# A change to a kernel

A Trainium2 kernel in raw Bass. Each change is traced through the code before it is run; then its result is given, and at the end why.

## The inputs

From the reference program:

~~~python
kernel_name = 'mk_flamingo_gated_d2_seqx_r8_1b9f37'
~~~

The reference program's inputs, by name, type and shape:

~~~text
x: float32 [16, 128, 256]
ctx_1024: float32 [16, 128, 128]
mask_BxS2_bf1: bool [16, 128]
g_xattn: float32 [2]
g_ffn: float32 [2]
L0_xattn_Wq: float32 [256, 2048]
L0_xattn_Wk: float32 [128, 2048]
L0_xattn_Wv: float32 [128, 2048]
L0_xattn_Wo: float32 [2048, 256]
L0_xattn_gq: float32 [128]
L0_xattn_gk: float32 [128]
L0_ffn_gate_W_packed: int32 [2048, 128]
L0_ffn_gate_scales: float32 [2048, 8]
L0_ffn_up_W_packed: int32 [2048, 128]
L0_ffn_up_scales: float32 [2048, 8]
L0_ffn_down_W_packed: int32 [256, 1024]
L0_ffn_down_scales: float32 [256, 64]
L1_xattn_Wq: float32 [256, 2048]
L1_xattn_Wk: float32 [128, 1024]
L1_xattn_Wv: float32 [128, 1024]
L1_xattn_Wo: float32 [2048, 256]
L1_ffn_W_router: float32 [8, 256]
L1_ffn_W_sgate: float32 [1, 256]
L1_ffn_Ws_gate_up: float32 [256, 1408]
L1_ffn_Ws_down: float32 [704, 256]
L1_ffn_We_gate_up: float32 [8, 256, 352]
L1_ffn_We_down: float32 [8, 176, 256]
~~~

## The kernel

This version passes the check below. Parts that the changes do not touch are left out, as marked.

~~~python
from contextlib import ExitStack
import concourse.bass as bass
from concourse import mybir
F32 = mybir.dt.float32
F32R = mybir.dt.float32r
I32 = mybir.dt.int32
U8 = mybir.dt.uint8
F8 = mybir.dt.float8e3
ALU = mybir.AluOpType
ACT = mybir.ActivationFunctionType
AX = mybir.AxisListType
P = 128
B = 16
D = 256
KD = D // P
H = 16
GB = 4
G = B // GB
# ... lines 19 to 24 left out
I_SH, I_MOE, E = 704, 176, 8
# ... lines 26 to 34 left out
        self.gates = self.sb("gates", [P, 4])
        self.half = self.sb("half", [P, 16])
        self.bn, self.mv, self.rstd = self.sb("bn", [P, GB, 6]), self.sb("mv", [P, 7, GB]), self.sb("rstd", [P, GB])
        self.bank = [ctx.enter_context(nc.psum_tensor(f"bank{i}", [P, N], F32)) for i in range(8)]
        self.sems = []
        self.x_loaded = self.sem("x_loaded_first"), self.sem("x_loaded_rest")
    def sem(self, name):
        self.sems.append(self.nc.alloc_semaphore(name))
        return self.sems[-1]
# ... lines 44 to 53 left out
def three_pass(nc, out, w, x, start, stop):
    nc.tensor.matmul(out, w[0], x[0], start=start, stop=False)
    nc.tensor.matmul(out, w[0], x[1], start=False, stop=False)
    return nc.tensor.matmul(out, w[1], x[0], start=False, stop=stop)
class TokenNorm:
    def __init__(self, nc, core, name):
        self.nc, self.core = nc, core
# ... lines 61 to 113 left out
        def sem(name):
            return core.sem(f"{name}_p{layer}")
# ... lines 116 to 277 left out
def quad_order(layer, j):
# ... lines 279 to 287 left out
    only = {"LNA": 2, "LNB": 2, "X": 3, "CT": 2, "CN": NQ - 1, "OUT": NQ, "E": NQ}
    order = []
# ... lines 290 to 319 left out
    last = [s for j in range(1, NQ) for s in quad_order(layer, j)
            if s[0] not in NEXT and not (j == NQ - 1 and s[0] in PROJ) and s[2] < NQ]
    last += [("LNF", 0, NQ)] + each(NQ, "W") + [("OUT", 0, NQ), ("E", 0, NQ), ("E", 1, NQ)]
    return {"start": start, "body": body, "last": last}
def attention(nc, core, layer, w, a, gate_up, norm, norm_after, packed):
    L = layer
    ctx_dram = a["ctx_1024"]
    with ExitStack() as ctx:
# ... lines 328 to 332 left out
        def sem(name):
            if name not in sems:
                sems[name] = core.sem(f"{name}_a{L}")
            return sems[name]
# ... lines 337 to 362 left out
        out_t = core.bank[0:2]
# ... lines 364 to 379 left out
        released = {"X": sem("x_split"), "CT": sem("ct_split"), "K": sem("k_copied"), "KT": sem("kt_copied"),
                    "Q": sem("q_tok_copied" if L == 0 else "q_copied"), "QT": sem("q_copied"), "E": sem("x_updated")}
        orders = orders_of(L)
        rings = {}
        for part, order in orders.items():
# ... lines 385 to 396 left out
        with nc.Block() as block:
# ... lines 398 to 515 left out
            def _(act):
                def step(part, g, name, i, j):
# ... lines 518 to 531 left out
                    elif name == "QTc":
                        nc.scalar.activation(q[:, (j + 1) % 2, :, i * P:(i + 1) * P], bank[:, :].rearrange("p (h t) -> p h t", t=P),
                                             ACT.Copy).then_inc(sem("q_copied"), 1)
                    elif name == "Qc":
                        nc.scalar.activation(q[:, (j + 1) % 2, i, :], bank[:, :], ACT.Copy).then_inc(sem("q_copied"), 1)
# ... lines 537 to 547 left out
                    elif name == "Th":
                        act.wait_ge(sem("t_filled"), nth(4, m, i))
                        nc.scalar.activation(pt[0][:, :], t_bank[:, :], ACT.Copy).then_inc(sem("pt_hi_ready"), 1)
                    elif name == "Ch":
                        act.wait_ge(sem("c_filled"), nth(4, m, i))
                        nc.scalar.activation(flat(pc[0][:, j % 2, i, :, :]), c_bank[:, :], ACT.Copy).then_inc(sem("pc_hi_ready"), 1)
                    elif name == "OUT":
                        act.wait_ge(sem("w_done"), g * H + H)
                        for e in range(KD):
                            nc.scalar.activation(out_sb[:, e, :], out_t[e][:, :], ACT.Copy).then_inc(sem("out_read"), 1)
                    elif name == "CN":
# ... lines 559 to 564 left out
                        nc.scalar.activation(flat(cn[0][:, :, :]), flat(src[:, :, :]), ACT.Copy).then_inc(sem("cn_hi_ready"), 1)
# ... lines 566 to 569 left out
            def _(dve):
                def step(part, g, name, i, j):
# ... lines 572 to 576 left out
                    elif name == "LNA":
                        if L == 0:
                            dve.wait_ge(core.x_loaded[part != "start"], 16 if part == "start" else 16 * (G - 1))
# ... lines 580 to 630 left out
                    elif name == "CN":
                        if L == 1:
                            dve.wait_ge(sem("ctx_loaded"), m * 16 + 16)
                            mask = w["mask_col"][:, bass.ds(m * GB, GB)].unsqueeze(2).to_broadcast([P, GB, P])
                            nc.vector.tensor_tensor(cm[:, :, :], ctx_raw[:, :, :], mask, ALU.mult).then_inc(sem("ctx_masked"), 1)
# ... lines 636 to 639 left out
                    elif name == "E":
                        dve.wait_ge(filled[name], nth(2, m, i))
                        here = flat(core.x[:, bass.ds(g * GB + 2 * i, 2), :])
                        nc.vector.scalar_tensor_tensor(out=here, in0=bank[:, :], scalar=core.gates[:, L:L + 1], in1=here,
                                                       op0=ALU.mult, op1=ALU.add).then_inc(sem("x_updated"), 1)
# ... lines 645 to 649 left out
            def _(pool):
                def step(part, g, name, i, j):
# ... lines 652 to 656 left out
                    elif name == "Rp":
                        pool.wait_ge(sem("rden_ready"), nth(4, m, i))
                        scale = rden[:, i % 2, :].unsqueeze(2).to_broadcast([P, QH, P])
                        nc.gpsimd.tensor_tensor(probs[:, i % 2, :, :], probs[:, i % 2, :, :], scale, ALU.mult).then_inc(sem("probs_scaled"), 1)
# ... lines 661 to 664 left out
                    elif name == "KH":
# ... lines 666 to 668 left out
                        nc.gpsimd.tensor_tensor(keys, keys, scale, ALU.mult).then_inc(sem("kh_ready"), 1)
# ... lines 670 to 676 left out
        core = Core(nc, whole)
# ... lines 678 to 743 left out
def feed_forward(nc, core, layer, a, out_dram, gate_up, early, norm, packed):
# ... lines 745 to 747 left out
    with ExitStack() as ctx:
# ... lines 749 to 753 left out
        def sem(name):
            if name not in sems:
                sems[name] = core.sem(f"{name}_f{L}")
            return sems[name]
# ... lines 758 to 783 left out
        if L == 1:
# ... lines 785 to 790 left out
            sums, rsums = sb("sums", [P, GB, 2]), sb("rsums", [P, GB, 2])
# ... lines 792 to 794 left out
        out_t, misc, g_bank, u_bank = core.bank[0:2], core.bank[2:4], core.bank[4:6], core.bank[6:8]
# ... lines 796 to 799 left out
        def steps(*words, groups=0):
            return [(word.split()[0], int(word.split()[1]), groups) for word in words]
# ... lines 802 to 804 left out
        def group_order(first_tile, finish, prepare, split):
            rest = ["FLUSH 0"] + [f"D {i}" for i in range(NT - LAG, NT)], ["OUT 0"]
            order = []
# ... lines 808 to 823 left out
        orders = {"start": start, "body": group_order(0, True, True, False), "last": group_order(0, True, False, False)}
# ... lines 825 to 827 left out
        released = {n: sem(f"{n.lower()}_released") for n in filled}
        rings = {}
        for part, order in orders.items():
# ... lines 831 to 847 left out
        with nc.Block() as block:
# ... lines 849 to 853 left out
            if L == 1:
                @block.sync
                def _(sp):
# ... lines 857 to 870 left out
                    with sp.Fori(0, G) as g:
                        sp.wait_ge(released["E"], g * 2 + 2)
                        sp.dma_start(out_dram[bass.ds(g * GB, GB)].rearrange("b s d -> s b d"),
                                     core.x[:, bass.ds(g * GB, GB), :]).then_inc(sem("stored"), 16)
                    sp.wait_ge(sem("stored"), 16 * G)
            @block.tensor
            def _(pe):
                def bank_free(part, g, step):
                    ring, slots = rings[part]
                    k = ring.index(step)
                    if k >= 2 or part != "start":
                        before, gb = (ring, g) if k >= 2 else (rings["body"][0], g - 1)
                        n, i, groups = before[k - 2]
                        pe.wait_ge(released[n], nth(per[n], gb + groups, i))
                    return misc[slots[step]]
                def step(part, g, name, i, groups):
# ... lines 887 to 894 left out
                    elif name == "GU":
                        if i == 0:
                            pe.wait_ge(released["X"], 2 * m + 2)
                        if L == 1 and part == "start" and i % 2 == 0:
                            pe.wait_ge(sem("gate_up_split"), i + 2)
                        if L == 0 and part == "start":
                            pe.wait_ge(released["DG"], i + 1)
# ... lines 902 to 920 left out
                    elif name == "F":
                        if part == "start" and i == 0:
                            pe.wait_ge(sem("owner_made"), 5)
                        if i == 0:
                            pe.wait_ge(released["FT"], m + 1)
                        last = nc.tensor.matmul(bank[:, :], w["owner"][:, i * P:(i + 1) * P], ft[:, bass.ds(m * N, N)], start=True, stop=True)
                    elif name == "D":
# ... lines 928 to 930 left out
                        if L == 0 and part == "start":
                            pe.wait_ge(released["DD"], i + 1)
# ... lines 933 to 946 left out
                    elif name == "RT":
                        if part == "start":
                            pe.wait_ge(released["SR"], 1)
                        pe.wait_ge(released["X"], 2 * m + 2)
# ... lines 951 to 953 left out
                    elif name == "RTT":
                        pe.wait_ge(released["RT"], m + 1)
# ... lines 956 to 967 left out
            def _(act):
                def gate_up_hi(i):
# ... lines 970 to 973 left out
                    for name in ("gate", "up"):
                        nc.scalar.activation(w[name][0][:, :, cols], w_raw[name][:, :, cols], ACT.Copy).then_inc(sem("gate_up_hi"), 1)
                def down_hi(i):
# ... lines 977 to 979 left out
                    nc.scalar.activation(w["down"][0][:, tiles, :], w_raw["down"][:, tiles, :], ACT.Copy).then_inc(sem("down_hi"), 1)
                def split_hi(m, i):
                    act.wait_ge(released["F"] if L == 1 else sem("up_read"), m * NT + i + 1)
                    nc.scalar.activation(hs[0][:, i % (LAG + 1), :], hid[:, i % 2, :], ACT.Copy).then_inc(sem("h_hi_ready"), 1)
                def step(part, g, name, i, groups):
                    m = g + groups
                    bank = misc[rings[part][1][(name, i, groups)]] if name in per else None
                    if name == "X":
                        act.wait_ge(filled[name], nth(2, m, i))
                        nc.scalar.activation(xt_of(0, i, m), bank[:, :], ACT.Copy).then_inc(sem("x_hi_ready"), 1)
                    elif name == "DG":
                        act.wait_ge(filled["DG"], i + 1)
                        nc.scalar.activation(gu[0][:, :, :, i * P:(i + 1) * P], bank[:, :].rearrange("p (s k n) -> p s k n", s=2, k=KD),
                                             ACT.Copy).then_inc(sem("dg_hi_ready"), 1)
                    elif name == "DD":
                        act.wait_ge(filled["DD"], i + 1)
                        nc.scalar.activation(w["down"][0][:, i, :], bank[:, 0:D], ACT.Copy).then_inc(sem("dd_hi_ready"), 1)
# ... lines 997 to 1000 left out
                    elif name == "SR":
                        act.wait_ge(filled["SR"], 1)
                        nc.scalar.activation(flat(w["router"][0][:, :, :]), bank[:, 0:D], ACT.Copy).then_inc(sem("router_hi"), 1)
# ... lines 1004 to 1010 left out
                    elif name == "OUT":
                        act.wait_ge(sem("down_done"), m * NT + NT)
                        for e in range(KD):
                            nc.scalar.activation(out_sb[:, e, :], out_t[e][:, :], ACT.Copy).then_inc(sem("out_read"), 1)
                    elif name == "RT":
                        act.wait_ge(filled["RT"], m + 1)
                        nc.scalar.activation(logit_t[:, :], bank[:, :], ACT.Copy).then_inc(released["RT"], 1)
# ... lines 1018 to 1020 left out
                    elif name == "TOP":
# ... lines 1022 to 1024 left out
                        nc.scalar.activation(w["factors"][:, :, 0:NF].bitcast(F32R), factor[:, :, :], ACT.Copy).then_inc(sem("factor_hi_ready"), 1)
                    elif name == "FT":
                        act.wait_ge(filled["FT"], m + 1)
                        nc.scalar.activation(ft[:, bass.ds(m * N, N)], bank[:, :], ACT.Copy).then_inc(released["FT"], 1)
# ... lines 1029 to 1031 left out
            def _(dve):
                CHAIN = 11
                def router_factors(name, m, bank):
                    steps = [{"RTT": 0, "SM": 1, "TOP": 6}[name]]
                    def chained(ins):
                        steps[0] += 1
                        ins.then_inc(sem("router_step"), 1)
                        dve.wait_ge(sem("router_step"), m * CHAIN + steps[0])
                    if name == "RTT":
                        nc.vector.tensor_copy(logit[:, :, :], bank[:, :].rearrange("p (b r) -> p b r", r=P)[:, :, 0:NF]).then_inc(released["RTT"], 1)
                        dve.wait_ge(released["RTT"], m + 1)
# ... lines 1043 to 1083 left out
                def step(part, g, name, i, groups):
# ... lines 1085 to 1090 left out
                    elif name == "X":
                        dve.wait_ge(sem("x_hi_ready"), nth(2, m, i))
                        nc.vector.tensor_tensor(xt_of(1, i, m), bank[:, :], f32(xt_of(0, i, m)),
                                                ALU.subtract).then_inc(released["X"], 1)
                    elif name == "SC":
# ... lines 1096 to 1099 left out
                        nc.vector.tensor_scalar(packed.scale[:, :, 2, :].rearrange("p t (e c) -> p t e c", e=KD),
                                                packed.scale_raw[:, 2 * P:3 * P].rearrange("p (e t c) -> p t e c", e=KD, c=4),
                                                4.0, None, ALU.mult).then_inc(sem("scaled"), 1)
# ... lines 1103 to 1112 left out
                    elif name == "DG":
                        dve.wait_ge(sem("dg_hi_ready"), i + 1)
                        hi, lo = (v[:, :, :, i * P:(i + 1) * P] for v in gu)
                        nc.vector.tensor_tensor(lo, bank[:, :].rearrange("p (s k n) -> p s k n", s=2, k=KD), f32(hi),
                                                ALU.subtract).then_inc(released["DG"], 1)
                    elif name == "DD":
                        dve.wait_ge(sem("dd_hi_ready"), i + 1)
                        hi, lo = (v[:, i, :] for v in w["down"])
                        nc.vector.tensor_tensor(lo, bank[:, 0:D], f32(hi), ALU.subtract).then_inc(released["DD"], 1)
# ... lines 1122 to 1125 left out
                    elif name == "SR":
                        dve.wait_ge(sem("router_hi"), 1)
                        nc.vector.tensor_tensor(flat(w["router"][1][:, :, :]), bank[:, 0:D], f32(flat(w["router"][0][:, :, :])),
                                                ALU.subtract).then_inc(released["SR"], 1)
                    elif name == "A":
                        wait_past(dve, sem("h_ready"), m * NT + max(i - 1, 0))
                        dve.wait_ge(sem("gate_read"), m * NT + i + 1)
                        nc.vector.tensor_tensor(hid[:, i % 2, :], act_g[:, i % 2, :], u_bank[i % 2][:, :], ALU.mult).then_inc(sem("up_read"), 1)
                        if i:
                            split_lo(m, i - 1)
                    elif name == "AF":
                        dve.wait_ge(filled["F"], m * NT + i + 1)
                        dve.wait_ge(sem("up_read"), m * NT + i + 1)
                        nc.vector.tensor_tensor(hid[:, i % 2, :], hid[:, i % 2, :], misc[rings[part][1][("F", i, 0)]][:, :],
                                                ALU.mult).then_inc(released["F"], 1)
# ... lines 1141 to 1148 left out
                    elif name == "E":
                        dve.wait_ge(filled[name], nth(2, m, i))
                        here = flat(core.x[:, bass.ds(m * GB + 2 * i, 2), :])
                        nc.vector.scalar_tensor_tensor(out=here, in0=bank[:, :], scalar=core.gates[:, 2 + L:3 + L], in1=here,
                                                       op0=ALU.mult, op1=ALU.add).then_inc(released[name], 1)
# ... lines 1154 to 1174 left out
            def _(pool):
                def step(part, g, name, i, groups):
# ... lines 1177 to 1179 left out
                    elif name == "VA":
# ... lines 1181 to 1185 left out
                        for nib in range(2):
                            pool.wait_ge(sem("placed"), 2 * i + nib + 1)
                            quarter = codes[:, i % 2, nib, :].bitcast(F8).rearrange("p (b e n) -> p b e n", e=16, n=4)[:, :, :, 3]
                            nc.gpsimd.tensor_tensor(value[:, i % 2, :].rearrange("p (b e n) -> p b e n", e=16, n=2)[:, :, :, nib], quarter, scale,
                                                    ALU.mult).then_inc(sem("value_ready"), 1)
# ... lines 1191 to 1199 left out
TILES = (2 * B * P + E * (P - 1)) // P
PAY = D + 2
SLOTS = 6
EI = I_MOE // 2
TOGETHER = 3
def routed_feed_forward(nc, core, a, out_dram, gate_up, norm):
    with ExitStack() as ctx:
# ... lines 1207 to 1211 left out
        def sem(name):
            if name not in sems:
                sems[name] = core.sem(f"{name}_f1")
            return sems[name]
        (ws_raw, ws_lo), (we_raw, we_lo) = gate_up[0]
        ds_raw, ds_lo = core.two_views("w_ds", [P, SLOTS, D], ctx)
# ... lines 1218 to 1224 left out
        xt = pair("xt", [P, G, KD * N])
# ... lines 1226 to 1228 left out
        before, ones = sb("before", [P, P], F32R), sb("ones", [P, P], F32R)
        NF = E + 1
        logit, shifted, expd = sb("logit", [P, GB, NF]), sb("shifted", [P, GB, NF]), sb("expd", [P, GB, NF])
        lmax, sums, rsums = sb("lmax", [P, GB]), sb("sums", [P, GB, 2]), sb("rsums", [P, GB, 2])
# ... lines 1233 to 1236 left out
        row_of, gate_w, gate_s = sb("row_of", [P, 2, B], I32), sb("gate_w", [P, 2, B]), sb("gate_s", [P, B])
        base, lane, pad_row = sb("base", [P, G + 1, E]), sb("lane", [P, 1]), sb("pad_row", [P, E], I32)
# ... lines 1239 to 1246 left out
        lo_space = xt_space + 4 * G * KD * N
        xs_raw = at("xs_raw", xt_space, [P, 3, PAY])
        y_sb = at("y_sb", xt_space + 4 * 3 * PAY + 8, [P, 3, D])
# ... lines 1250 to 1253 left out
        ht = [at(f"ht_{n}", lo_space + 4096 + 2048 * k, [P, 2, 2 * P], F32R) for k, n in enumerate(("hi", "lo"))]
        past = at("past", lo_space, [P, 40, E])
        de_flat = [v[:, :, :, :].rearrange("p c e d -> p c (e d)") for v in de]
        prod = nc.alloc_sbuf_tensor_at("prod_f1", [P, 2, 3, GB * E], F32, offset=(nc.sbuf_base + 31) // 32 * 32)
        assert (nc.sbuf_base + 31) // 32 * 32 + 768 <= nc.sbuf_usable_end
        pay_space = xt_space - (4 * B * PAY + 31) // 32 * 32
        y_tok = at("y_tok", pay_space, [P, 2, GB, 2 * D])
        rows_in = nc.dram_tensor("rows_in", (E * REGION, PAY), F32, kind="Internal").ap()
# ... lines 1262 to 1285 stand in the diff
            extras.setdefault(10 + e, []).append(f"SX {e}")
        def steps(*words):
            return [(w.split()[0], *(int(n) for n in w.split()[1:])) for w in words]
        def finish(m):
            return steps(f"FL {m}", f"D {m} 4", f"D {m} 5")
# ... lines 1291 to 1302 stand in the diff
            return out + steps(*extras.get(s, []))
# ... lines 1304 to 1320 stand in the diff
            nth[s] = sum(t[0] == s[0] for t in nth)
        filled = {n: sem(f"{n.lower()}_filled") for n in ("X", "SR", "RT", "RK", "E", "XT")}
        released = {n: sem(f"{n.lower()}_released") for n in filled}
        def bank_of(step):
            return misc[ring.index(step) % 2]
        def xt_of(part, k, m):
            return xt[part][:, m, k * N:(k + 1) * N]
        with nc.Block() as block:
            @block.sync
            def _(sp):
# ... lines 1331 to 1337 left out
                for c in range(2):
                    sp.dma_start(de_raw[0:EI, c, :, :], a["L1_ffn_We_down"][:, c * EI:(c + 1) * EI, :].rearrange("e p d -> p e d")).then_inc(sem("de_loaded"), 16)
                sp.wait_ge(sem("table_ready"), 1)
                sp.wait_ge(sem("rows_sent"), 16 * (2 * B + E))
                for j in range(TILES):
                    if j % TOGETHER == 0:
                        _, rows = nc.values_load_multi_w_load_instructions(
                            row_i[0:1, j:min(j + TOGETHER, TILES)], [mybir.EngineType.SP], min_val=0, max_val=E * REGION - P,
                            skip_runtime_bounds_check_because="the table holds rows of the experts' regions")
                    row = rows[j % TOGETHER]
                    if j >= 3:
                        sp.wait_ge(filled["XT"], j - 2)
                        sp.wait_ge(sem("dest_ready"), j - 2)
                    sp.dma_start(xs_raw[:, j % 3, :], rows_in[bass.ds(row, P), :]).then_inc(sem(f"xs_loaded{j % 3}"), 16)
                for k in range(3):
                    sp.wait_ge(sem(f"y_sent{k}"), 16 * len(range(k, TILES, 3)))
                for m in range(2):
                    sp.dma_start(y_tok[:, m, :, :], by_token[:, m * GB:(m + 1) * GB, :]).then_inc(sem(f"y_back{m}"), 16)
                for m in range(2, G):
                    sp.wait_ge(sem("combined"), m - 1)
                    sp.dma_start(y_tok[:, m % 2, :, :], by_token[:, m * GB:(m + 1) * GB, :]).then_inc(sem(f"y_back{m % 2}"), 16)
                for m in range(G):
                    sp.wait_ge(sem("combined"), m + 1)
                    if m == G - 1:
                        sp.wait_ge(released["E"], 2 * G)
                    sp.dma_start(out_dram[m * GB:(m + 1) * GB].rearrange("b s d -> s b d"),
                                 core.x[:, m * GB:(m + 1) * GB, :]).then_inc(sem("stored"), 16)
                sp.wait_ge(sem("stored"), 16 * G)
            @block.tensor
            def _(pe):
                def ring_bank(step):
                    k = ring.index(step)
                    if k >= 2:
                        old = ring[k - 2]
                        pe.wait_ge(released[old[0]], nth[old] + 1)
                    return misc[k % 2]
                experts = []
                for step in order:
# ... lines 1376 to 1384 left out
                    elif name == "SR":
# ... lines 1386 to 1388 left out
                        last.then_inc(filled["SR"], 1)
                    elif name == "RT":
                        m, = arg
                        if m == 0:
                            pe.wait_ge(released["SR"], 1)
                        pe.wait_ge(released["X"], 2 * m + 2)
                        for b in range(GB):
                            for k in range(KD):
                                last = three_pass(nc, bank[:, b * 16:(b + 1) * 16], [xt_of(p, k, m)[:, b * P:(b + 1) * P] for p in range(2)],
                                                  [r[:, k, :] for r in router], k == 0, k == KD - 1)
                        last.then_inc(filled["RT"], 1)
                    elif name == "RK":
# ... lines 1401 to 1409 left out
                        last.then_inc(filled["RK"], 1)
                    elif name == "GU":
                        s, = arg
                        m, i = divmod(s, SLOTS)
                        if i == 0:
                            pe.wait_ge(released["X"], 2 * m + 2)
                        if m == 0:
                            pe.wait_ge(sem("ws_split"), i + 1)
# ... lines 1418 to 1423 stand in the diff
                            cols = slice(half * I_SH + i * P, half * I_SH + i * P + width(i))
                            for k in range(KD):
                                last = three_pass(nc, banks[s % 2][0:width(i), :], [v[:, k, cols] for v in ws], [xt_of(p, k, m) for p in range(2)],
                                                  k == 0, k == KD - 1)
                        last.then_inc(sem("up_filled"), 1)
                    elif name == "D":
                        m, i = arg
                        s = m * SLOTS + i
                        pe.wait_ge(sem("h_ready"), s + 1)
                        if m == 0:
# ... lines 1434 to 1441 stand in the diff
                        last.then_inc(sem("down_done"), 1)
                    elif name == "E":
                        m, half = arg
                        pe.wait_ge(sem("out_freed"), 2 * m + 2)
                        for t in range(2):
                            for e in range(KD):
# ... lines 1448 to 1450 left out
                    elif name == "XT":
# ... lines 1452 to 1455 left out
                        last.then_inc(filled["XT"], 1)
                    elif name == "GE":
                        j, = arg
                        if j % TOGETHER == 0:
                            if j == 0:
                                pe.wait_ge(sem("table_ready"), 1)
                            _, values = nc.values_load_multi_w_load_instructions(
                                expert_i[0:1, j:min(j + TOGETHER, TILES)], [mybir.EngineType.PE], min_val=0, max_val=E - 1,
                                skip_runtime_bounds_check_because="the table holds counts of experts, at most E - 1")
                            experts.extend(values)
                        pe.wait_ge(released["XT"], j + 1)
                        if j == 0:
                            pe.wait_ge(sem("we_split"), E)
                        if j < 2:
                            pe.wait_ge(sem("gate_freed"), AHEAD)
                            pe.wait_ge(sem("up_freed"), AHEAD)
                        else:
                            pe.wait_ge(sem("e_hid_ready"), j - 1)
                        for k in range(KD):
                            last = three_pass(nc, g_bank[j % 2][:, 0:2 * I_MOE], [v[:, j % 2, k * P:(k + 1) * P] for v in xs],
                                              [v[:, k, bass.ds(experts[j] * (2 * I_MOE), 2 * I_MOE)] for v in we], k == 0, k == KD - 1)
                        last.then_inc(sem("ge_filled"), 1)
                    elif name == "HT":
# ... lines 1479 to 1485 stand in the diff
                    elif name == "DN":
                        j, = arg
# ... lines 1488 to 1499 stand in the diff
            def _(act):
                def split_hi(s):
                    r = width(s % SLOTS)
                    act.wait_ge(sem("up_freed"), s + 1)
                    nc.scalar.activation(hs[0][0:r, s % 3, :], hid[0:r, s % 2, :], ACT.Copy).then_inc(sem("h_hi_ready"), 1)
                for step in order:
                    name, arg = step[0], step[1:]
                    bank = bank_of(step) if step in ring else None
                    if name == "X":
                        m, k = arg
                        act.wait_ge(filled["X"], nth[step] + 1)
                        nc.scalar.activation(xt_of(0, k, m), bank[:, :], ACT.Copy).then_inc(sem("x_hi_ready"), 1)
                    elif name == "SH":
# ... lines 1513 to 1515 left out
                        for half in range(2):
                            cols = slice(half * I_SH + i * P, half * I_SH + i * P + width(i))
                            nc.scalar.activation(ws[0][:, :, cols], ws_raw[:, :, cols], ACT.Copy).then_inc(sem("ws_hi"), 1)
                    elif name == "SD":
# ... lines 1520 to 1522 left out
                        nc.scalar.activation(ds[0][0:width(i), i, :], ds_raw[0:width(i), i, :], ACT.Copy).then_inc(sem("ds_hi"), 1)
                    elif name == "SE":
                        e, = arg
                        cols = slice(e * 2 * I_MOE, (e + 1) * 2 * I_MOE)
                        nc.scalar.activation(we[0][:, :, cols], we_raw[:, :, cols], ACT.Copy).then_inc(sem("we_hi"), 1)
                    elif name == "SX":
# ... lines 1529 to 1531 left out
                        nc.scalar.activation(de[0][0:EI, :, e, :], de_raw[0:EI, :, e, :], ACT.Copy).then_inc(sem("de_hi"), 1)
                    elif name == "SR":
                        act.wait_ge(filled["SR"], 1)
                        nc.scalar.activation(flat(router[0][:, :, :]), bank[:, 0:32], ACT.Copy).then_inc(sem("router_hi"), 1)
                    elif name == "A":
                        s, = arg
                        r = width(s % SLOTS)
                        act.wait_ge(sem("up_filled"), s + 1)
                        nc.scalar.activation(act_g[0:r, s % 2, :], g_bank[s % 2][0:r, :], ACT.Silu).then_inc(sem("gate_freed"), 1)
                        if s % SLOTS:
                            split_hi(s - 1)
                    elif name == "FL":
                        m, = arg
                        split_hi(m * SLOTS + SLOTS - 1)
                    elif name == "OUT":
                        m, = arg
                        act.wait_ge(sem("down_done"), (m + 1) * SLOTS)
                        for e in range(KD):
                            nc.scalar.activation(out_sb[:, e, :], out_t[e][:, :], ACT.Copy).then_inc(sem("out_freed"), 1)
                    elif name == "RL":
# ... lines 1552 to 1554 left out
                    elif name == "XT":
                        j, = arg
                        act.wait_ge(filled["XT"], j + 1)
                        if j >= 2:
                            act.wait_ge(sem("ge_filled"), j - 1)
                        nc.scalar.activation(xs[0][:, j % 2, :], bank[:, 0:KD * P], ACT.Copy).then_inc(sem("xs_hi_ready"), 1)
# ... lines 1561 to 1566 left out
                    elif name == "HT":
                        j, = arg
                        act.wait_ge(sem("ht_filled"), j + 1)
                        if j >= 2:
                            act.wait_ge(sem("dn_filled"), j - 1)
                        nc.scalar.activation(ht[0][0:EI, j % 2, :], u_bank[j % 2][0:EI, 0:2 * P], ACT.Copy).then_inc(sem("ht_hi_ready"), 1)
                    elif name == "DN":
                        j, = arg
# ... lines 1575 to 1581 stand in the diff
                def chained(ins):
                    count[0] += 1
                    ins.then_inc(sem("router_step"), 1)
                    dve.wait_ge(sem("router_step"), count[0])
                def split_lo(s):
                    r = width(s % SLOTS)
                    dve.wait_ge(sem("h_hi_ready"), s + 1)
                    nc.vector.tensor_tensor(hs[1][0:r, s % 3, :], hid[0:r, s % 2, :], f32(hs[0][0:r, s % 3, :]), ALU.subtract).then_inc(sem("h_ready"), 1)
                def probabilities():
                    chained(nc.vector.tensor_reduce(sums[:, :, 0:1], expd[:, :, 1:NF], AX.X, ALU.add))
                    chained(nc.vector.tensor_scalar(sums[:, :, 1:2], expd[:, :, 0:1], 1.0, None, ALU.add))
                    chained(nc.vector.reciprocal(rsums[:, :, :], sums[:, :, :]))
                    chained(nc.vector.tensor_tensor(facts[:, 1, :, :], expd[:, :, 1:NF], rsums[:, :, 0:1].to_broadcast([P, GB, E]), ALU.mult))
                def ranks():
# ... lines 1596 to 1600 left out
                    chained(nc.vector.tensor_tensor(ties[:, :, :, :], ties[:, :, :, :], tri[:, :, :].unsqueeze(1).to_broadcast([P, GB, E, E]), ALU.mult))
                    chained(nc.vector.tensor_tensor(above[:, :, :, :], above[:, :, :, :], ties[:, :, :, :], ALU.add))
                    chained(nc.vector.tensor_reduce(rank[:, :, :], above[:, :, :, :], AX.X, ALU.add))
                def places(m, bank):
                    placed = bank[:, 0:GB * E].rearrange("p (b e) -> p b e", e=E)
                    nc.vector.tensor_tensor(facts[:, 0, :, :], placed, base[:, m:m + 1, :].to_broadcast([P, GB, E]), ALU.add)
                    nc.vector.tensor_tensor(base[:, m + 1, :], base[:, m, :], bank[:, 64:64 + E], ALU.add).then_inc(released["RK"], 1)
                    dve.wait_ge(released["RK"], m + 1)
                    chained(nc.vector.tensor_tensor(prod[:, :, :, :], chosen[:, :, :, :].rearrange("p r b e -> p r (b e)").unsqueeze(2).to_broadcast([P, 2, 3, GB * E]),
                                                    facts[:, :, :, :].rearrange("p q b e -> p q (b e)").unsqueeze(1).to_broadcast([P, 2, 3, GB * E]), ALU.mult))
# ... lines 1611 to 1614 left out
                    nc.vector.tensor_scalar(gate_w[:, :, own], picked[:, :, 1, :], core.gates[:, 3:4], None, ALU.mult)
                    nc.vector.tensor_copy(pay[:, own, D + 1:D + 2], picked[:, 0, 2, :].unsqueeze(2)).then_inc(sem("places_ready"), 1)
                def table():
                    dve.wait_ge(sem("up_filled"), 2 * SLOTS)
# ... lines 1619 to 1622 left out
                    nc.vector.tensor_scalar(pad_row[:, :], base[:, G, :], lane[:, 0:1], None, ALU.add)
                    chained(nc.vector.tensor_tensor(n, base[:, G, :], base[:, 0, :], ALU.subtract))
# ... lines 1625 to 1627 left out
                    chained(nc.vector.tensor_tensor(mine, tri[:, :, :], nt.unsqueeze(1).to_broadcast([P, E, E]), ALU.mult))
# ... lines 1629 to 1643 left out
                for step in order:
# ... lines 1645 to 1648 left out
                    elif name == "LNB":
                        m, = arg
                        norm.normalise(dve, m, pay[:, m * GB:(m + 1) * GB, 0:D], sem("xn_ready"))
                    elif name == "X":
                        m, k = arg
                        dve.wait_ge(sem("x_hi_ready"), nth[step] + 1)
                        nc.vector.tensor_tensor(xt_of(1, k, m), bank[:, :], f32(xt_of(0, k, m)), ALU.subtract).then_inc(released["X"], 1)
                    elif name == "SH":
# ... lines 1657 to 1662 left out
                    elif name == "SD":
# ... lines 1664 to 1667 left out
                    elif name == "SR":
                        dve.wait_ge(sem("router_hi"), 1)
                        nc.vector.tensor_tensor(flat(router[1][:, :, :]), bank[:, 0:32], f32(flat(router[0][:, :, :])), ALU.subtract).then_inc(released["SR"], 1)
                    elif name == "A":
                        s, = arg
                        r = width(s % SLOTS)
# ... lines 1674 to 1676 left out
                        nc.vector.tensor_tensor(hid[0:r, s % 2, :], act_g[0:r, s % 2, :], u_bank[s % 2][0:r, :], ALU.mult).then_inc(sem("up_freed"), 1)
                        if s % SLOTS:
                            split_lo(s - 1)
                    elif name == "FL":
                        m, = arg
                        split_lo(m * SLOTS + SLOTS - 1)
                    elif name == "E":
                        m, half = arg
                        dve.wait_ge(filled["E"], nth[step] + 1)
                        for t in range(2):
                            b = m * GB + 2 * half + t
                            last = nc.vector.scalar_tensor_tensor(out=core.x[:, b, :], in0=bank[:, t * D:(t + 1) * D], scalar=gate_s[:, b:b + 1],
                                                                  in1=core.x[:, b, :], op0=ALU.mult, op1=ALU.add)
                        last.then_inc(released["E"], 1)
                    elif name == "RL":
                        m, = arg
                        dve.wait_ge(filled["RT"], m + 1)
                        nc.vector.tensor_copy(logit[:, :, :], bank_of(("RT", m))[:, 0:64].rearrange("p (b r) -> p b r", r=16)[:, :, 0:NF]).then_inc(released["RT"], 1)
                        dve.wait_ge(released["RT"], m + 1)
                        chained(nc.vector.tensor_reduce(lmax[:, :], logit[:, :, 1:NF], AX.X, ALU.max))
                        nc.vector.tensor_scalar(shifted[:, :, 0:1], logit[:, :, 0:1], -1.0, None, ALU.mult)
                        nc.vector.tensor_tensor(shifted[:, :, 1:NF], logit[:, :, 1:NF], lmax[:, :].unsqueeze(2).to_broadcast([P, GB, E]),
                                                ALU.subtract).then_inc(sem("shifted_ready"), 1)
# ... lines 1700 to 1709 stand in the diff
                        if m:
                            dve.wait_ge(filled["RK"], m)
                        nc.vector.tensor_scalar(member[:, :], flat(rank[:, :, :]), 2.0, None, ALU.is_lt).then_inc(sem("member_ready"), 1)
                    elif name == "RK":
                        m, = arg
                        if m == 0:
                            dve.wait_ge(sem("counted"), 6)
                        dve.wait_ge(filled["RK"], m + 1)
                        places(m, bank)
                    elif name == "TB":
                        table()
                    elif name == "XT":
# ... lines 1722 to 1726 left out
                        nc.vector.tensor_tensor(xs[1][:, j % 2, :], bank[:, 0:KD * P], f32(xs[0][:, j % 2, :]), ALU.subtract).then_inc(released["XT"], 1)
                        dve.wait_ge(sem("goal_ready"), j + 1)
                        nc.vector.tensor_tensor(dest[:, j:j + 1], goal[:, j:j + 1], spill[:, j:j + 1], ALU.min).then_inc(sem("dest_ready"), 1)
                    elif name == "GE":
# ... lines 1731 to 1734 left out
                        nc.vector.tensor_tensor(e_hid[:, j % 2, :], e_act[:, j % 2, :], g_bank[j % 2][:, I_MOE:2 * I_MOE], ALU.mult).then_inc(sem("e_hid_ready"), 1)
                    elif name == "HT":
                        j, = arg
                        dve.wait_ge(sem("ht_hi_ready"), j + 1)
                        nc.vector.tensor_tensor(ht[1][0:EI, j % 2, :], u_bank[j % 2][0:EI, 0:2 * P], f32(ht[0][0:EI, j % 2, :]), ALU.subtract).then_inc(sem("ht_ready"), 1)
                    elif name == "CB":
                        m, = arg
# ... lines 1742 to 1747 stand in the diff
                                last = nc.vector.scalar_tensor_tensor(out=here, in0=y_tok[:, m % 2, b, r * D:(r + 1) * D], scalar=gate_w[:, r, m * GB + b:m * GB + b + 1],
                                                                      in1=here, op0=ALU.mult, op1=ALU.add)
                            if r == 0:
                                last.then_inc(sem("half_combined"), 1)
                                dve.wait_ge(sem("half_combined"), m + 1)
                        last.then_inc(sem("combined"), 1)
                        if m == G - 1:
                            dve.wait_ge(sem("combined"), G)
            @block.gpsimd
            def _(pool):
                nc.gpsimd.memset(router_raw[0:16, :], 0.0).then_inc(sem("router_zeroed"), 1)
                def constants():
# ... lines 1760 to 1773 left out
                    pool.wait_ge(filled["SR"], 1)
# ... lines 1775 to 1777 left out
                for step in order:
                    name, arg = step[0], step[1:]
                    if name == "LNA":
                        norm.root(pool, *arg)
                    elif name == "SR":
# ... lines 1783 to 1788 left out
                    elif name == "SX":
                        e, = arg
                        pool.wait_ge(sem("de_hi"), e + 1)
                        nc.gpsimd.tensor_tensor(de[1][0:EI, :, e, :], de_raw[0:EI, :, e, :], f32(de[0][0:EI, :, e, :]), ALU.subtract).then_inc(sem("de_split"), 1)
                    elif name == "RK":
# ... lines 1794 to 1798 left out
                    elif name == "TB":
                        pool.wait_ge(sem("up_filled"), 2 * SLOTS)
# ... lines 1801 to 1807 left out
                    elif name == "DN":
                        j, = arg
                        pool.wait_ge(sem("dest_ready"), j + 1)
                        pool.wait_ge(sem("y_ready"), j + 1)
                        scatter(y_sb[:, j % 3, :], dest[:, j:j + 1], rows_out[:, :], sem(f"y_sent{j % 3}"))
# ... lines 1813 to 1833 left out
~~~

## The check

Each version is built for the chip and then run in the instruction-level simulator with its race detector on. The run must end, and the outputs must be finite and agree with the reference within bounds. A version can fail by a data race, a semaphore race, a deadlock, NaN or inf, wrong values, a read of memory that it has not written, or a refusal by the build. The simulator fills memory that was never written with NaN and refuses most reads of bytes that still belong to an earlier tile. The race detector takes semaphore waits and drains, with what follows from them, as order. Queue order serves between TensorE's matmuls and transposes, except in the row-tile case below; on another engine it does not order a compute instruction's write after an earlier compute instruction's read, whatever the distance. It also counts as data races, when nothing orders them, two engines on one PSUM bank and 32-partition quadrant, reads included; two matmuls from different row tiles of one tiling mode into one bank and quadrant; and two Pool instructions in which different Q7 cores both read or both write the same 16 partitions, the cores being counted from each operand's start partition. A wait on an engine's compute instruction covers its earlier compute instructions. Most reads of SBUF or PSUM bytes last written under another tensor's name are refused, padding included.

## Change 1, to the kernel above

~~~diff
--- before.py
+++ after.py
@@ -1262,24 +1262,28 @@
         rows_out = nc.dram_tensor("rows_out", (2 * B * P + TILES * P, D), F32, kind="Internal").ap()
         by_token = rows_out[0:2 * B * P].rearrange("(b s r) d -> s b (r d)", s=P, r=2)
         out_t, misc, g_bank, u_bank = core.bank[0:2], core.bank[2:4], core.bank[4:6], core.bank[6:8]
-        AHEAD = 18
+        AHEAD = 21
         def width(i):
             return min(P, I_SH - i * P)
         extras = {
-            0: ["SR 0", "RT 0", "LNA 1", "SH 2"],
-            1: ["RL 0", "LNB 1", "SH 3", "SD 0"],
-            2: ["X 1 0", "X 1 1", "RS 0", "SH 4", "SD 1"],
-            3: ["RK 0", "RT 1", "LNA 2", "SH 5", "SD 2"],
-            4: ["RL 1", "LNB 2", "SD 3"],
-            5: ["X 2 0", "X 2 1", "RS 1", "SD 4", "SD 5"],
-            6: ["RK 1", "RT 2", "LNA 3"],
-            7: ["RL 2", "LNB 3"],
-            8: ["X 3 0", "X 3 1", "RS 2"],
-            9: ["RK 2", "RT 3"],
-            10: ["RL 3"],
-            11: ["RS 3"],
-            12: ["RK 3"],
-            13: ["TB 0"],
+            0: ["SR 0", "RT 0", "SH 2", "SH 3"],
+            1: ["RL 0", "SH 4", "SD 0"],
+            2: ["RS 0", "LNA 1", "SH 5", "SD 1"],
+            3: ["RQ 0", "LNB 1", "SD 2"],
+            4: ["X 1 0", "X 1 1", "SD 3"],
+            5: ["RK 0", "RT 1", "SD 4", "SD 5"],
+            6: ["RL 1", "RS 1"],
+            7: ["RQ 1", "LNA 2"],
+            8: ["RK 1", "LNB 2"],
+            9: ["X 2 0", "X 2 1", "RT 2"],
+            10: ["RL 2", "RS 2"],
+            11: ["RQ 2", "LNA 3"],
+            12: ["RK 2", "LNB 3"],
+            13: ["X 3 0", "X 3 1", "RT 3"],
+            14: ["RL 3", "RS 3"],
+            15: ["RQ 3"],
+            16: ["RK 3"],
+            17: ["TB 0"],
         }
         for e in range(E):
             extras.setdefault(2 + e, []).append(f"SE {e}")
@@ -1291,12 +1295,12 @@
         def slot(s):
             m, i = divmod(s, SLOTS)
             out = steps(f"GU {s}")
-            if i == 0 and s not in (0, AHEAD):
+            if i == 0 and s:
                 out += finish(m - 1)
-            if s < AHEAD and m and i in (1, 2):
+            if m and i in (1, 2):
                 out += steps(f"E {m - 1} {i - 1}")
             out += steps(f"A {s}")
-            if i == 0 and s not in (0, AHEAD):
+            if i == 0 and s:
                 out += steps(f"OUT {m - 1}")
             if i >= 2:
                 out += steps(f"D {m} {i - 2}")
@@ -1304,17 +1308,16 @@
         order = steps("SH 0", "LNB 0", "X 0 0", "X 0 1", "SH 1")
         for s in range(AHEAD):
             order += slot(s)
-        order += finish(2) + steps("XT 0", "OUT 2")
+        order += steps("XT 0")
         for j in range(TILES + 1):
             order += steps(f"XT {j + 1}") if j + 1 < TILES else []
             order += steps(f"GE {j}") if j < TILES else []
             order += steps(f"HT {j - 1}") if j else []
             order += steps(f"DN {j - 2}") if j >= 2 else []
-            order += steps(f"E 2 {j - 2}") if j in (2, 3) else []
-        order += slot(AHEAD)[:1] + steps(f"DN {TILES - 1}") + slot(AHEAD)[1:] + steps("CB 0")
-        for s in range(AHEAD + 1, AHEAD + SLOTS):
-            order += slot(s) + (steps(f"CB {s - AHEAD}") if s - AHEAD < G else [])
-        order += finish(3) + steps("OUT 3", "E 3 0", "E 3 1")
+        order += slot(AHEAD)[:1] + steps(f"DN {TILES - 1}") + slot(AHEAD)[1:]
+        for s in range(AHEAD + 1, G * SLOTS):
+            order += slot(s)
+        order += steps("CB 0") + finish(G - 1) + steps("CB 1", f"OUT {G - 1}", "CB 2", f"E {G - 1} 0", f"E {G - 1} 1", "CB 3")
         ring = [s for s in order if s[0] in ("X", "SR", "RT", "RK", "E", "XT")]
         nth = {}
         for s in order:
@@ -1418,6 +1421,7 @@
                         if s in (AHEAD, AHEAD + 1):
                             pe.wait_ge(sem("e_hid_ready"), TILES)
                             pe.wait_ge(sem("ht_ready"), TILES)
+                            pe.wait_ge(sem("y_ready"), TILES - 1 + s - AHEAD)
                         for half, (banks, freed) in enumerate(((g_bank, "gate_freed"), (u_bank, "up_freed"))):
                             if s >= 2:
                                 pe.wait_ge(sem(freed), s - 1)
@@ -1434,8 +1438,6 @@
                             pe.wait_ge(sem("ds_split"), i + 1)
                         if i == 0 and m:
                             pe.wait_ge(sem("out_freed"), 2 * m)
-                        if i == 0 and m == G - 1:
-                            pe.wait_ge(sem("y_ready"), TILES)
                         for e in range(KD):
                             last = three_pass(nc, out_t[e][:, :], [v[0:width(i), i, e * P:(e + 1) * P] for v in ds],
                                               [v[0:width(i), s % 3, :] for v in hs], i == 0, i == SLOTS - 1)
@@ -1479,7 +1481,7 @@
                         j, = arg
                         pe.wait_ge(sem("e_hid_ready"), j + 1)
                         if j >= 2:
-                            pe.wait_ge(sem("ht_ready"), j - 1)
+                            pe.wait_ge(sem("y_ready"), j - 1)
                         for c in range(2):
                             last = nc.tensor.transpose(u_bank[j % 2][0:EI, c * P:(c + 1) * P], e_hid[:, j % 2, c * EI:(c + 1) * EI], core.ident[:, :])
                         last.then_inc(sem("ht_filled"), 1)
@@ -1488,12 +1490,8 @@
                         pe.wait_ge(sem("ht_ready"), j + 1)
                         if j == 0:
                             pe.wait_ge(sem("de_split"), E)
-                        if j < 2:
-                            pe.wait_ge(sem("out_freed"), 2 * (G - 1))
-                        else:
-                            pe.wait_ge(sem("y_ready"), j - 1)
                         for c in range(2):
-                            last = three_pass(nc, out_t[j % 2][:, 0:D], [v[0:EI, j % 2, c * P:(c + 1) * P] for v in ht],
+                            last = three_pass(nc, u_bank[j % 2][:, D:2 * D], [v[0:EI, j % 2, c * P:(c + 1) * P] for v in ht],
                                               [v[0:EI, c, bass.ds(experts[j] * D, D)] for v in de_flat], c == 0, c == 1)
                         last.then_inc(sem("dn_filled"), 1)
             @block.scalar
@@ -1575,7 +1573,7 @@
                         act.wait_ge(sem("dn_filled"), j + 1)
                         if j >= 3:
                             act.wait_ge(sem(f"y_sent{j % 3}"), 16 * (j // 3))
-                        nc.scalar.activation(y_sb[:, j % 3, :], out_t[j % 2][:, 0:D], ACT.Copy).then_inc(sem("y_ready"), 1)
+                        nc.scalar.activation(y_sb[:, j % 3, :], u_bank[j % 2][:, D:2 * D], ACT.Copy).then_inc(sem("y_ready"), 1)
             @block.vector
             def _(dve):
                 count = [0]
@@ -1700,10 +1698,12 @@
                     elif name == "RS":
                         m, = arg
                         dve.wait_ge(sem("exp_ready"), m + 1)
+                        probabilities()
+                        nc.vector.tensor_scalar(gate_s[:, m * GB:(m + 1) * GB], rsums[:, :, 1:2].rearrange("p b r -> p (b r)"), core.gates[:, 3:4], None, ALU.mult)
+                    elif name == "RQ":
+                        m, = arg
                         if m == 0:
                             dve.wait_ge(sem("tri_made"), 2)
-                        probabilities()
-                        nc.vector.tensor_scalar(gate_s[:, m * GB:(m + 1) * GB], rsums[:, :, 1:2].rearrange("p b r -> p (b r)"), core.gates[:, 3:4], None, ALU.mult)
                         ranks()
                         nc.vector.tensor_scalar(chosen[:, 0, :, :], rank[:, :, :], 0.0, None, ALU.is_equal)
                         nc.vector.tensor_scalar(chosen[:, 1, :, :], rank[:, :, :], 1.0, None, ALU.is_equal)
@@ -1742,6 +1742,8 @@
                         dve.wait_ge(sem(f"y_back{m % 2}"), 16 * (m // 2 + 1))
                         if m == 0:
                             dve.wait_ge(released["E"], 2 * (G - 1))
+                        if m == G - 1:
+                            dve.wait_ge(released["E"], 2 * G)
                         for r in range(2):
                             for b in range(GB):
                                 here = core.x[:, m * GB + b, :]
~~~

### Trace

1. Hunks in order.
   - `AHEAD` goes 18 to 21. `extras` is respread over slots 0..17, `RS` is split into `RS` and `RQ`, and `TB 0` moves from slot 13 to 17.
   - `slot`: `finish`, `E` and `OUT` conditions lose their `AHEAD` cases.
   - Order: `finish(2)`, `OUT 2` and `E 2` move into slots 18..20. The tail becomes CB 0, finish, CB 1, OUT 3, CB 2, E 3 0, E 3 1, CB 3.
   - PE `GU` at s = 21, 22 gains a `y_ready` wait. `D` loses its own.
   - `HT` waits on `y_ready` instead of `ht_ready`. `DN` loses its j < 2 / else waits and writes `u_bank[j % 2][:, D:2 * D]`. ACT `DN` reads the same place.
   - DVE: `RQ` branch; `CB` at m = 3 waits on released E.

2. Sizes: H width 704 gives SLOTS = 6. TILES = (4096 + 1016) // 128 = 39, so the last tile is 38, in bank parity 0. Slots run 0..23. Slot 20 is (3, 2) and slot 21 is (3, 3).

3. Does DN share u_bank safely with HT? HT j writes columns 0..255 on partitions 0..87. ACT reads them (`ht_hi_ready`), then DVE reads after that wait and increments `ht_ready`. DN j waits `ht_ready` j+1, so both reads have ended before it writes columns 256..511. ACT reads after `dn_filled` j+1. The bank's next writer is HT j+2, which waits `y_ready` j+1, the read of DN j. For j = 2 that is y_ready 1; for j = 20, 19; for j = 38, 37. No two engines meet in the bank.

4. Accumulation bits: DN's first matmul has start at c = 0, which the Trainium skill's PSUM page says clears bits over the whole 2 KiB bank on the written quadrants, not data. HT's columns are already consumed and do not accumulate. HT j+1, issued before DN j, uses the other bank. The three-pass group is uninterrupted in its own bank. A [128, 256] fp32 half fills exactly bytes 1024..2047.

5. First tiles: HT 0 and HT 1 have no y_ready wait. GE 0 and GE 1 wait gate_freed 21 and up_freed 21, so slots 0..20 have left g_bank and u_bank before them on PE. Closed.

6. Return to shared slots: GU 21 writes parity 1. Its last tile is 37. The added wait is y_ready 39-1+0 = 38, which covers DN 37's read. DN 38, in parity 0, is issued after GU 21. GU 22 writes parity 0 and waits y_ready 39, covering DN 38. e_hid_ready 39 covers g_bank. The parity matches; with 18 the offsets would have been the other way round.

7. Does that wait form a cycle? y_ready 38 comes from ACT's DN 37 in iteration 39, before GU 21 in order. ACT reaches DN 38 before A 21; PE issues GU 21 and then DN 38. ACT's DN needs `y_sent` from Pool, which needs only earlier y_ready and dest_ready. No cycle.

8. Is out_t left open across the routed part? D 3 0 at slot 20 starts banks 0 and 1, and D 3 1 comes at slot 21. No routed step now touches banks 0 or 1. D 3 0 waits out_freed 6, from OUT 2 at slot 18. The removed waits guarded only DN's former use.

9. Buffers live across the routed part: hs[1] (s = 19) and hid[0] (s = 20). At A 21 split(20) writes hs[2], last read by D 2 5 (s = 17) in slot 18. At A 22 split(21) writes hs[0], read by D 3 0, which is before GU 21. The up_freed waits cover both. Whether e_hid or xs overlay hid is in left-out lines; the printed xs_raw, y_sb and ht lie in xt. xs_raw and y_sb end at 6176 bytes (groups 0, 1) and ht lies in the low part's group 1. Only group 3 of xt is still needed.

10. Ring of misc banks: X00 X01 SR RT0 | X10 X11 RK0 RT1 | E00 E01 RK1 X20 X21 RT2 | RK2 E10 X30 X31 RT3 E11 RK3 | E20 E21 XT0 and on. X11 waits RT0's release (RL 0, slot 1). E01 waits RT1 (RL 1, slot 6). RT2 waits X20. E10 waits RT2 (RL 2, slot 10). RK3 waits RT3 (RL 3, slot 14). E21 waits RK3 (slot 16), XT0 waits E20, E30 waits XT 37. Every release precedes the wait in common order.

11. Weights: GU 2 and 3 need SH 2 and 3 (slot 0), GU 4 SH 4 (slot 1), GU 5 SH 5 (slot 2). D 0 0..5 sit in slots 2..6, with SD 0 in slot 1 up to SD 4 and 5 in slot 5. GU 6, 12, 18 need X 1, 2, 3, at slots 4, 9, 13. SX 7 is in slot 17, before DN 0.

12. Does the RS/RQ split expose `facts`, `chosen` or `expd`? RS m / RQ m / RK m slots are 2/3/5, 6/7/8, 10/11/12, 14/15/16. RL 1, 2, 3 come at 6, 10, 14, after the preceding RK. RS 1 writes facts row 1 only after its chained reduce was waited on, which covers places(0)'s reads. RQ 1 writes chosen after chained ranks. `gate_s` is written without an increment, but RQ's chained waits come before E 0. tri_made now stands directly before ranks; the printed probabilities() has no tri. member's overwrite still waits filled RK m.

13. Could the VectorE stale read bite on chosen? places waits filled RK, and its released RK wait covers the earlier DVE writes. Closed.

14. TB waits up_filled 12, and `past` covers group 0's low part; RT 0 and 1 stand before GU 11. Moving it later only adds slack. SP still waits table_ready.

15. Tail: CB 0 needs released E 6 (E 2 at slots 19, 20) and y_back0 16, which needs only y_sent. CB 2 needs combined 1, CB 3 combined 2. E 3 updates group 3 and CB 3 waits released E 8, so the read after write is ordered. SP's store waits combined 4 and E 8. OUT 3 rewrites out_sb after down_done 24, later on PE than E 2.

16. Weighing: no fault in printed lines. The riskiest new access is GU 21 writing u_bank[1] with DN 38 pending, closed by y_ready 38 and the parity of tile 38. A remaining doubt is an unseen overlay on hid or hs. The forecast is a pass.

Verdict before the run: it passes the check (chance of passing: 86 in 100).

### Result

The version passed the check. It also gave the right result on a Trainium2 chip.

## Why change 1 passed

A near version failed with a data race:

~~~text
PsumBankConflict: PSUM bank conflict (core 0): PE WRITE(bank6) and the earlier Activation READ(bank6) both use PSUM bank 6, partitions 0-31, and nothing orders them: the earlier instruction is Activation instruction #1462 and engine PE is only synchronized with Activation instructions through #1460.
Prior Instruction I-12377 : ACT Activation wait:S[dn_filled_f1]>=1 out=[dt.float32@y_sb_f1_8759_set:[[768, 128], [1, 256]]] in=[dt.float32@bank6_set+256:[[512, 128], [1, 256]], 0, 1, 0] func=ActivationFunctionType.Copy  update:S[y_ready_f1]++1
[cut]
~~~

From that version to this one:

~~~diff
--- before.py
+++ after.py
@@ -1263,5 +1263,5 @@
         by_token = rows_out[0:2 * B * P].rearrange("(b s r) d -> s b (r d)", s=P, r=2)
         out_t, misc, g_bank, u_bank = core.bank[0:2], core.bank[2:4], core.bank[4:6], core.bank[6:8]
-        AHEAD = 20
+        AHEAD = 21
         def width(i):
             return min(P, I_SH - i * P)
@@ -1482,5 +1482,5 @@
                         pe.wait_ge(sem("e_hid_ready"), j + 1)
                         if j >= 2:
-                            pe.wait_ge(sem("ht_ready"), j - 1)
+                            pe.wait_ge(sem("y_ready"), j - 1)
                         for c in range(2):
                             last = nc.tensor.transpose(u_bank[j % 2][0:EI, c * P:(c + 1) * P], e_hid[:, j % 2, c * EI:(c + 1) * EI], core.ident[:, :])
@@ -1491,6 +1491,4 @@
                         if j == 0:
                             pe.wait_ge(sem("de_split"), E)
-                        if j >= 2:
-                            pe.wait_ge(sem("y_ready"), j - 1)
                         for c in range(2):
                             last = three_pass(nc, u_bank[j % 2][:, D:2 * D], [v[0:EI, j % 2, c * P:(c + 1) * P] for v in ht],
~~~

The tightest new place is `u_bank[j % 2]`, where tile j's transposes use columns 0..255 and DN j uses `[:, D:2 * D]`. ACT copies that half into `y_sb` and increments `y_ready`. The bank's next writer is HT j+2, which is issued before DN j+2. HT's `pe.wait_ge(sem("y_ready"), j - 1)` for j = 2 waits for 1, which is the read of DN 0. DN 2 comes later on PE, so it needs no wait of its own.

In the near version HT waited for `ht_ready` j-1, and the `y_ready` wait stood in DN. The message names ACT instruction #1462, `I-12377`, which waits `dn_filled_f1` >= 1 and reads bank6 from +256, so it is DN 0's copy. The PE writer of bank6 is not named by step, but the printed lines leave only HT 2: it is the first writer of that bank after DN 0, and the next one, DN 2, waits `y_ready` 1 in the near version. The changed `AHEAD` acts at the slots before and after the tiles and in the waits of GE 0 and GE 1 for the slots before them, so it does not order this pair. The columns differ, but the bank and partitions 0-31 are shared. The rule is in the message, and the Trainium skill's PSUM page states it too: two engines on one bank and quadrant must be ordered, whatever the bytes.

The chip gave the right result for this version. The near version on a chip is not run.

The trace in hindsight. Step 3 decided it: HT j+2 waits `y_ready` j+1, after DN j's read, with 1 at j = 2 and 37 at j = 38. That is the access the near version leaves open. Step 16 ranked GU 21 on `u_bank[1]` as riskier, closed by `y_ready` 38; the near run shows that the HT wait matters as well. Step 9 left open whether `e_hid` or `xs` overlay `hid` or `hs` in left-out lines; the passing run settles that no harm follows.

To carry over. When a second result moves into another half of a PSUM bank already in use, find the first instruction that reuses the bank, not the one that reuses the same columns, and check that its wait covers the last reader of either half.
